# A change to a kernel

A Trainium2 kernel in raw Bass. Each change is traced through the code before it is run; then its result is given, and at the end why.

## The inputs

From the reference program:

~~~python
kernel_name = 'mk_prb_d2_jaxref_r8_5a176e'
~~~

The reference program's inputs, by name, type and shape:

~~~text
L0_attn_x: float32 [8, 256, 128]
L0_attn_norm_g: float32 [128]
L0_attn_norm_b: float32 [128]
L0_attn_f_Win: float32 [512, 128]
L0_attn_f_convw: float32 [256, 1, 4]
L0_attn_f_convb: float32 [256]
L0_attn_f_Wx: float32 [40, 256]
L0_attn_f_Wdt: float32 [256, 8]
L0_attn_f_bdt: float32 [256]
L0_attn_f_Alog: float32 [256, 16]
L0_attn_f_D: float32 [256]
L0_attn_f_Wout: float32 [128, 256]
L0_attn_b_Win: float32 [512, 128]
L0_attn_b_convw: float32 [256, 1, 4]
L0_attn_b_convb: float32 [256]
L0_attn_b_Wx: float32 [40, 256]
L0_attn_b_Wdt: float32 [256, 8]
L0_attn_b_bdt: float32 [256]
L0_attn_b_Alog: float32 [256, 16]
L0_attn_b_D: float32 [256]
L0_attn_b_Wout: float32 [128, 256]
L0_ffn_W1: float32 [8, 128, 512]
L0_ffn_b1: float32 [8, 512]
L0_ffn_W2: float32 [8, 512, 128]
L0_ffn_b2: float32 [8, 128]
L0_ffn_Wr: float32 [128, 8]
L0_ffn_br: float32 [8]
L0_ffn_gamma: float32 [128]
L0_ffn_beta: float32 [128]
L1_attn_norm1_w: float32 [128]
L1_attn_norm2_w: float32 [128]
L1_attn_g_wq: float32 [128, 128]
L1_attn_g_kv_down: float32 [128, 32]
L1_attn_g_k_up: float32 [32, 32]
L1_attn_g_v_up: float32 [32, 32]
L1_attn_g_wo: float32 [128, 128]
L1_attn_l_wq: float32 [128, 128]
L1_attn_l_wk: float32 [128, 32]
L1_attn_l_wv: float32 [128, 32]
L1_attn_l_wo: float32 [128, 128]
L1_ffn_Wg: float32 [128, 8]
L1_ffn_W1: float32 [8, 128, 512]
L1_ffn_W2: float32 [8, 512, 128]
~~~

## The kernel

This version passes the check below. Parts that the changes do not touch are left out, as marked.

~~~python
from contextlib import ExitStack
import concourse.bass as bass
from concourse import mybir
from concourse.bass import ds
F32 = mybir.dt.float32
BF16 = mybir.dt.bfloat16
F16 = mybir.dt.float16
U32 = mybir.dt.uint32
ALU = mybir.AluOpType
ACT = mybir.ActivationFunctionType
AX = mybir.AxisListType
P = 128
D = 128
SEQS, SEQ = 8, 256
TOK = SEQS * SEQ
TILES = TOK // P
INNER = 256
HALVES = INNER // P
# ... lines 19 to 21 left out
LN_EPS = 1e-5
RMS_EPS = 1e-6
EXPERTS = 8
HIDDEN = 512
CHUNKS = HIDDEN // P
HEADS, KV, HD = 16, 4, 8
# ... lines 28 to 32 left out
COLS = 512
PAIRS = TOK // COLS
# ... lines 35 to 43 left out
PAIRS0 = 2 * SEQS
# ... lines 45 to 47 left out
RING = 4
# ... lines 49 to 54 left out
SIGNALS = [
# ... lines 56 to 68 left out
    "bias_ready", "moe_bias", "e0_up", "e0_gelu", "e0_down", "e0_added", "ln0_step", "ln0_var", "ln0_pow", "ln0_added",
# ... lines 70 to 74 left out
    "turn_q", "turn_copied", "scores_ready", "probs_ready", "av_done", "den_done",
    "ones_ready", "av_copied", "out_ready",
]
def timeline():
# ... lines 79 to 94 stand in the diff
        if p == PAIRS0 - 1:
            readers += events("zero")
        if p % 2 and p < PAIRS0 - 1:
            readers += [("level0", p // 2, 0), ("level0", p // 2, 1)]
        readers += events(others.get(p, ""))
    readers += events("dt01 t0")
    order += events("t0")
    start = len(order)
# ... lines 103 to 124 left out
        before = rest[(ahead[n - 1] + 1 if n else 0):at]
        placed += [rest[at]] + before
    rest = placed + rest[ahead[-1] + 1:]
    for part in range(2):
        rest.insert(rest.index(("state", 2 * part)) + 1, ("level0", SEQS - 1, part))
    last = rest.index(("end",))
    rest[last:] = tail + events("A23 S23 B23 C23 T23")
    for g in range(PAIRS + 1, STEPS):
        for j, n in ((13, 2), (11, 1), (10, 0)):
            rest.insert(rest.index(("state", g * STATES + j)), ("n", g - PAIRS - 1, n))
    for j, n in ((7, 1), (5, 0)):
        rest.insert(rest.index(("state", (STEPS - 1) * STATES + j)), ("rms", n))
    return order, readers + rest
# ... lines 138 to 144 stand in the diff
    def put(at, *ev):
        slots.setdefault(at, []).append(ev)
    for b in range(2 * SEQS):
        for part, at in enumerate((-3, -2, 0)):
# ... lines 149 to 152 left out
    for G in range(GROUPS):
        for name, at in (("rms", -17), ("T", -14), ("L", -12), ("Q", -11), ("K", -9), ("sqr", -8), ("inv", -7), ("split", -6),
# ... lines 155 to 157 left out
    order, readers = [], []
# ... lines 159 to 202 left out
def build(nc, a, out):
    with ExitStack() as ctx:
        def sb(name, shape, dt=F32):
            return ctx.enter_context(nc.sbuf_tensor(name, shape, dt))
        sem = {name: ctx.enter_context(nc.semaphore(name)) for name in SIGNALS}
        ps = ctx.enter_context(nc.psum_tensor("ps", [P, 8, 512], F32))
        x_sb = sb("x_sb", [P, TILES, D])
        xn = sb("xn", [P, TILES, D])
        xm = sb("xm", [P, TILES, D])
        sq = sb("sq", [P, TILES, D])
        xnT = sb("xnT", [P, TOK])
        xmT = sb("xmT", [P, TOK])
        acc = sb("acc", [P, TILES, D])
# ... lines 216 to 224 left out
        l0 = ExitStack()
        def sb(name, shape, dt=F32):
            return l0.enter_context(nc.sbuf_tensor(name, shape, dt))
        w_in = sb("w_in", [P, 2, 2 * INNER])
# ... lines 229 to 235 stand in the diff
        dt = sb("dt", [P, 2, HALVES, COLS])
        dtu = sb("dtu", [P, 2, HALVES, COLS])
        dt_a = sb("dt_a", [P, COLS])
        bcx = sb("bcx", [XROWS + 1, COLS])
        row = sb("row", [P, 2 * HALVES, RANK + 1])
        dtuT = sb("dtuT", [P, COLS])
        bT = sb("bT", [P, 4, STATES])
        b_sb = sb("b_sb", [P, B_RING, COLS])
        c_sb = sb("c_sb", [P, C_RING, COLS])
        w_r = sb("w_r", [P, EXPERTS])
        br = sb("br", [SEQS, EXPERTS])
        b2 = sb("b2", [EXPERTS, D])
        gb = sb("gb", [P, 2, D])
        small = sb("small", [SEQS, 16, EXPERTS])
        iota8 = sb("iota8", [SEQS, EXPERTS])
        pooled = sb("pooled", [P, SEQS])
# ... lines 252 to 256 left out
        seqstat = sb("seqstat", [P, 2, 4, 2])
# ... lines 258 to 260 left out
        wbuf = e0.enter_context(nc.sbuf_tensor("wbuf", [P, RING, PACK], F32))
# ... lines 262 to 268 left out
        yg = sb("yg", [P, HALVES, COLS])
        l0.close()
        def sb(name, shape, dt=F32):
            return ctx.enter_context(nc.sbuf_tensor(name, shape, dt))
# ... lines 273 to 308 left out
        Y_BANK, SIDE_BANK = 4, 7
        DECAY_BANKS = (0, 1, 2)
        H_BANKS = (3, 6)
        PREP_BANK, TURN_BANK, AV_BANK = 6, 7, 4
        BACK_BANK = TURN_BANK
        side = ps[:, SIDE_BANK, :]
# ... lines 315 to 332 left out
        def seqs(t):
            return t.rearrange("p (b t) -> p b t", t=SEQ)
        @block.sync
        def _(sp):
# ... lines 337 to 348 left out
            sp.dma_start(br[:], a["br"].partition_broadcast(SEQS)).then_inc(sem["gate_weights_loaded"], 16)
            sp.dma_start(b2[:], a["b2"]).then_inc(sem["gate_weights_loaded"], 16)
            sp.dma_start(iota8[:], a["iota8"].partition_broadcast(SEQS)).then_inc(sem["gate_weights_loaded"], 16)
            sp.dma_start(gb[:, 0], a["gamma"].partition_broadcast(P)).then_inc(sem["gate_weights_loaded"], 16)
            sp.dma_start(gb[:, 1], a["beta"].partition_broadcast(P)).then_inc(sem["gate_weights_loaded"], 16)
# ... lines 354 to 359 left out
            def store_bc(g):
                sp.wait_ge(sem["side_free"], SIDE["x", g] + 1)
# ... lines 362 to 373 left out
            def load_l1():
                sp.wait_ge(sem["side_free"], SIDE["dt", STEPS - 1, 1] + 1)
# ... lines 376 to 397 left out
                sp.wait_ge(sem["out_ready"], k + 1)
                sp.dma_start(out.rearrange("(t p) d -> p t d", p=P)[:, rows], x_sb[:, rows]).then_inc(sem["out_stored"], 16)
            sp.wait_ge(sem["out_stored"], 4 * 16)
        @block.gpsimd
# ... lines 402 to 409 stand in the diff
                pool.wait_ge(sem["row_zeroed"], 2)
                pool.wait_ge(sem["consts_loaded"], 48)
                pool.tensor_copy(row[:, :, RANK:RANK + 1].rearrange("p (d h) n -> p d h n", d=2),
                                 par[:, :, :, TAPS + 1:TAPS + 2]).then_inc(sem["row_ready"], 1)
            bias_row()
            def scale_taps(i):
# ... lines 416 to 419 left out
                pool.tensor_tensor(w_tap[:, dr, :, cols_c], taps[:, dr, :, cols_c],
                                   w_in[:, dr, cols_c].unsqueeze(1).broadcast_to([P, TAPS, P]), ALU.mult).then_inc(sem["tap_ready"], 1)
            def second_level(k):
                rows = slice(0, 4) if k == 0 else slice(4, TILES)
                n = 3 * STAGE["V"]["V", 1, k]
                pool.wait_ge(sem["ln_pow"], STAGE["B"]["B", 0, 3 if k else 0] + 1)
# ... lines 426 to 429 left out
                pool.tensor_scalar(level[:, 0, rows], level[:, 1, rows], 1.0 / D, LN_EPS, ALU.mult, ALU.add).then_inc(sem["level_step"], 1)
# ... lines 431 to 447 left out
            def block_pow(k):
                rows = slice(4 * k, 4 * k + 4)
                pool.wait_ge(sem["m_sq"], k + 1)
                pool.tensor_scalar(stat[:, 0, rows], stat[:, 2, rows], 1.0 / D, LN_EPS, ALU.mult, ALU.add).then_inc(sem["m_step"], 1)
# ... lines 452 to 456 left out
            def first_rms_pow():
                pool.wait_ge(sem["q_sq"], 1)
                pool.tensor_scalar(level[:, 1, 0:GT], level[:, 2, 0:GT], 1.0 / D, RMS_EPS, ALU.mult, ALU.add).then_inc(sem["q_var"], 1)
                pool.wait_ge(sem["q_var"], 1)
                pool.tensor_tensor(level[:, 2, 0:GT], level[:, 1, 0:GT], halfc[:, 0:GT], ALU.pow).then_inc(sem["q_pow"], 1)
            for ev in MAIN_READERS:
# ... lines 463 to 466 left out
                elif ev[:2] == ("C", 1) and ev[2]:
                    rows = slice(4 * ev[2], 4 * ev[2] + 4)
                    pool.wait_ge(sem["level_ready"], 2)
                    pool.wait_ge(sem["ln_done"], STAGE["C"]["C", 0, 3] + 1)
                    pool.tensor_tensor(xm[:, rows], xn[:, rows], level[:, 2, rows].unsqueeze(2).broadcast_to([P, 4, D]), ALU.mult) \
                        .then_inc(sem["ln_done"], 1)
                elif ev[0] == "B":
                    rows = slice(4 * ev[2], 4 * ev[2] + 4)
                    pool.wait_ge(sem["ln_var"], STAGE["B"][ev] + 1)
# ... lines 476 to 498 left out
                elif ev[0] == "dt":
                    _, g, half = ev
                    n = HALVES * g + half
                    pool.wait_ge(sem["side_free"], SIDE[ev] + 1)
                    pool.wait_ge(sem["u_ready"], g + 1)
                    after(pool, "drive_ready", drives_before(STATES * HALVES * max(g - 1, 0)))
                    if g > 1:
                        pool.wait_ge(sem["side_ready"], SIDE["t", g - 2] + 1)
                    pool.tensor_tensor(dtu[:, g % 2, half], dt[:, g % 2, half], u_s[:, g % 2, half], ALU.mult) \
                        .then_inc(sem["dtu_ready"], 1)
                    if n == 0:
                        pool.wait_ge(sem["dtu_ready"], 1)
                        pool.wait_ge(sem["e0_down"], PAIRS0)
                        drive_half(0, 0)
                elif ev[0] == "level0" and ev[2] == (ev[1] == SEQS - 1):
                    b = ev[1]
                    pool.wait_ge(sem["ln0_var"], b + 1)
                    pool.tensor_tensor(seqstat[:, b % 2, 3], seqstat[:, b % 2, 2], halfc[:, 0:2], ALU.pow) \
                        .then_inc(sem["ln0_pow"], 1)
            times_c(ALL - 1, 1)
            rows = slice(TILES - 4, TILES)
            pool.wait_ge(sem["ln_var"], STAGE["B"]["B", 2, 3] + 1)
# ... lines 521 to 528 left out
        def _(act):
            act.preload_act_table_set("natural_log_exp_and_others")
            def norm_part(ev):
                kind, use, k = ev
                rows, toks = slice(4 * k, 4 * k + 4), slice(k * 512, (k + 1) * 512)
                if kind == "S":
                    act.wait_ge(sem["ln_centred"], STAGE["A"]["A", use, k] + 1)
                    act.activation(sq[:, rows], xm[:, rows], ACT.Square).then_inc(sem["ln_squared"], 1)
                elif kind == "T":
                    act.wait_ge(sem["ln_turned"], STAGE["T"][ev] + 1)
                    if use != 1:
                        act.activation(xnT[:, toks], ps[:, k], ACT.Copy).then_inc(sem["ln_copied"], 1)
                    else:
                        act.activation(xmT[:, toks], ps[:, 6], ACT.Identity,
                                       scale=cols[:, 0:1], bias=cols[:, 1:2]).then_inc(sem["ln_copied"], 1)
            def copy_taps(i):
                dr, half = divmod(i, HALVES)
                act.wait_ge(sem["taps_spread"], i + 1)
                act.activation(taps[:, dr, :, half * P:half * P + P], ps[:, 4 + i % 2].rearrange("p (k c) -> p k c", c=P), ACT.Copy) \
                    .then_inc(sem["taps_copied"], 1)
            def gelu(p):
                after(act, "e0_down", p - 1)
                for c in range(CHUNKS):
                    act.wait_ge(sem["e0_up"], 2 * p + c // 2 + 1)
                    act.activation(hT[:, p % 2, c], ps[:, 2 * (p % 2) + c // 2, (c % 2) * SEQ:(c % 2 + 1) * SEQ], ACT.Gelu,
                                   bias=wbuf[:, p % RING, HIDDEN + c:HIDDEN + c + 1]).then_inc(sem["e0_gelu"], 1)
            def side_part(ev):
                kind, g, half = (*ev, 0)[:3]
                dr = g // PAIRS
                act.wait_ge(sem["side_ready"], SIDE[ev] + 1)
                if kind == "u":
                    after(act, "u_ready", g)
                    act.activation(u_s[:, g % 2, half], side, ACT.Identity, bias=par[:, dr, half, TAPS:TAPS + 1]).then_inc(sem["side_free"], 1)
# ... lines 562 to 575 stand in the diff
                elif kind == "t":
                    act.activation(dtuT[:], side, ACT.Copy).then_inc(sem["side_free"], 1)
                elif kind == "x":
                    after(act, "bc_stored", 16 * g)
                    act.wait_ge(sem["row_zeroed"], 2)
                    act.activation(bcx[0:XROWS], ps[0:XROWS, SIDE_BANK], ACT.Copy).then_inc(sem["side_free"], 1)
                else:
                    n = HALVES * g + half
                    bank = dt_bank(g, half)
                    if n == 0:
                        act.preload_act_table_set("natural_log_exp_and_others")
                    if n == 1:
                        act.wait_ge(sem["side_free"], SIDE["dt", 0, 0] + 1)
                    act.activation(dt_a[:], bank, ACT.Abs).then_inc(sem["dt_abs"], 1)
                    act.wait_ge(sem["dt_abs"], n + 1)
# ... lines 591 to 596 stand in the diff
                act.wait_ge(sem["side_ready"], SIDE[ev] + 1)
                if g:
                    act.wait_ge(sem["side_ready"], SIDE["finish", g - 1] + 1)
                act.activation(yT[:, half], side, ACT.Copy).then_inc(sem["side_free"], 1)
            def state(N):
                g, j = N // STATES, N % STATES
                lo = 0 if g >= PAIRS else 1
                if j == 0:
                    act.wait_ge(sem["a_ready"], 1)
                for half in range(HALVES):
                    q = 2 * N + half
                    if j == 0:
                        act.wait_ge(sem["side_free"], SIDE["dt", g, half] + 1)
# ... lines 610 to 613 left out
                    act.activation(seqs(decay_bank(q))[:, :, lo:lo + SEQ - 1],
                                   seqs(dt[:, g % 2, half])[:, :, lo:lo + SEQ - 1],
                                   ACT.Exp, scale=negA[:, g // PAIRS, half, j:j + 1]).then_inc(sem["decay_ready"], 1)
                if N + 1 < ALL and turned(N + 1):
                    scale_drive(N + 1)
            def scale_drive(N):
                g, j, n = N // STATES, N % STATES, turned_before(N)
                if n == 0:
                    act.wait_ge(sem["e0_down"], PAIRS0)
                act.wait_ge(sem["side_free"], SIDE["t", g] + 1)
                act.wait_ge(sem["side_free"], SIDE["b", g] + 1)
# ... lines 625 to 633 left out
            def gate():
# ... lines 635 to 639 left out
            def copy_xt(ev):
                k = ev[1]
                act.wait_ge(sem["side_ready"], SIDE[ev] + 1)
                act.activation(xnT[:, k * 512:(k + 1) * 512], side, ACT.Copy).then_inc(sem["side_free"], 1)
            def route_exp(part):
                if part == 0:
                    act.wait_ge(sem["side_free"], SIDE["logits", 0] + 1)
# ... lines 647 to 649 left out
            def block_norm(k, step):
                ts = range(4 * k, 4 * k + 4)
                if step == 0:
                    act.wait_ge(sem["side_free"], SIDE["finish", PAIRS + k] + 1)
# ... lines 654 to 681 left out
            for ev in MAIN_READERS:
# ... lines 683 to 698 left out
                elif ev[0] == "first":
                    act.wait_ge(sem["level_ready"], 1)
                    act.wait_ge(sem["ln_done"], STAGE["C"]["C", 0, 0] + 1)
                    for t in range(4):
                        ins = act.activation(xm[:, t], xn[:, t], ACT.Copy, scale=level[:, 2, t:t + 1])
                    ins.then_inc(sem["ln_first"], 1)
                elif ev[0] == "w":
                    copy_taps(ev[1])
                elif ev == ("gate", 0):
# ... lines 708 to 713 stand in the diff
                    act.wait_ge(sem["consts_loaded"], 48)
                    act.activation(negA[:], par[:, :, :, TAPS + 3:], ACT.Exp).then_inc(sem["a_exp"], 1)
            def prepare(ev):
                kind, G = ev[0], ev[1]
# ... lines 718 to 720 left out
                if kind == "rms":
# ... lines 722 to 725 left out
                    else:
                        act.wait_ge(sem["ln_done"], STAGE["C"]["C", 2, k] + 1)
                    act.activation(sq[:, rows], (acc if l else xn)[:, rows], ACT.Square).then_inc(sem["rms_sq"], 1)
# ... lines 729 to 732 left out
                elif kind == "L":
                    act.wait_ge(sem["prep_ready"], PREP[ev] + 1)
                    act.activation(latT[:, cols_k], ps[0:LAT, PREP_BANK], ACT.Copy).then_inc(sem["prep_free"], 1)
                elif kind == "K":
# ... lines 737 to 739 left out
                    act.activation(v_ring[:, r, :, :, 0:HD],
                                   ps[:, PREP_BANK, 0:GT * 2 * KV * HD].rearrange("p (t c) -> p t c", t=GT)[:, :, KV * HD:]
                                   .rearrange("p t (g d) -> p t g d", d=HD), ACT.Copy).then_inc(sem["v_ready"], 1)
# ... lines 743 to 760 left out
                elif kind == "O1":
                    act.wait_ge(sem["prep_ready"], PREP[ev] + 1)
                    act.activation(xmT[:, cols_k], ps[:, PREP_BANK], ACT.Copy).then_inc(sem["prep_free"], 1)
# ... lines 764 to 816 left out
            def copy_av(n):
# ... lines 818 to 820 left out
                act.activation(avT[:, n % 2], ps[:, AV_BANK + n % 2], ACT.Copy).then_inc(sem["av_copied"], 1)
# ... lines 822 to 829 left out
        def _(dve):
# ... lines 831 to 836 left out
            def negate():
# ... lines 838 to 841 left out
                dve.wait_ge(sem["ln_copied"], STAGE["T"]["T", 1, PAIRS - 1] + 1)
                for q in FIRST_USE[0]:
                    zero_boundary(q, 0)
            def norm_part(ev):
                kind, use, k = ev
# ... lines 847 to 849 left out
                def over(t):
                    return t.unsqueeze(2).broadcast_to([P, 4, D])
# ... lines 852 to 855 left out
                        dve.wait_ge(sem["side_free"], SIDE["finish", PAIRS + k] + 1)
# ... lines 857 to 868 left out
                elif kind == "C" and use != 1:
                    dve.wait_ge(sem["ln_pow"], STAGE["B"]["B", use, k] + 1)
                    dve.wait_ge(sem["ln_centred"], STAGE["A"]["A", use, k] + 1)
                    dve.tensor_tensor(dst[:, rows], xm[:, rows], over(stat[:, 3, rows]), ALU.mult).then_inc(sem["ln_done"], 1)
            def side_part(ev):
                kind, g, half = (*ev, 0)[:3]
                dr = g // PAIRS
                if kind == "dt":
                    dve.wait_ge(sem["dt_ln"], HALVES * g + half + 1)
                    after(dve, "decay_ready", STATES * HALVES * (g - 1))
                    dve.scalar_tensor_tensor(out=dt[:, g % 2, half], in0=dt_bank(g, half), scalar=0.0, in1=dt_a[:],
                                             op0=ALU.max, op1=ALU.add).then_inc(sem["side_free"], 1)
            def scan(N, half):
# ... lines 882 to 895 left out
                dve.tensor_tensor_scan(h_of(q)[:, turn], decay_bank(q)[:, turn], source[:, turn], 0.0,
                                       ALU.mult, ALU.add).then_inc(sem["scan_done"], 1)
# ... lines 898 to 919 left out
            def gate_y(g):
                for half in range(HALVES):
                    dve.wait_ge(sem["y_added"], STATES * HALVES * (g + 1) - 1 + half)
                    if g:
                        dve.wait_ge(sem["side_ready"], SIDE["y", g - 1, half] + 1)
                    dve.tensor_tensor(yg[:, half], ps[:, Y_BANK + half], z_s[:, g % 2, half], ALU.mult) \
                        .then_inc(sem["gated"], 1)
            def finish(ev):
                g = ev[1]
                rows = slice(4 * (g % PAIRS), 4 * (g % PAIRS) + 4)
                dve.wait_ge(sem["side_ready"], SIDE[ev] + 1)
                if g >= PAIRS:
                    dve.wait_ge(sem["side_free"], SIDE["finish", g - PAIRS] + 1)
                else:
                    dve.wait_ge(sem["ln0_added"], SEQS)
                dve.tensor_tensor((x_sb if g >= PAIRS else acc)[:, rows], acc[:, rows],
                                  side.rearrange("p (t d) -> p t d", d=D), ALU.add).then_inc(sem["side_free"], 1)
            def gate():
                step = [0]
                def link(ins):
                    step[0] += 1
                    ins.then_inc(sem["gate_step"], 1)
                    dve.wait_ge(sem["gate_step"], step[0])
                s = small
                dve.wait_ge(sem["gate_weights_loaded"], 96)
                dve.wait_ge(sem["side_ready"], SIDE["gate", 0] + 1)
                dve.scalar_tensor_tensor(out=s[:, 0], in0=side[0:SEQS, 0:EXPERTS], scalar=1.0 / SEQ, in1=br[:],
                                         op0=ALU.mult, op1=ALU.add).then_inc(sem["side_free"], 1)
                dve.wait_ge(sem["side_free"], SIDE["gate", 0] + 1)
# ... lines 949 to 967 left out
                link(dve.tensor_tensor(s[:, 14], s[:, 12], s[:, 13], ALU.add))
                link(dve.tensor_tensor(wdiag[:], ident[0:SEQS, 0:SEQS].unsqueeze(2).broadcast_to([SEQS, SEQS, 2]),
                                       s[:, 11, 0:2].unsqueeze(1).broadcast_to([SEQS, SEQS, 2]), ALU.mult))
                assert step[0] == 14
            def gate_copy(k):
                dve.wait_ge(sem["side_ready"], SIDE["gate", k] + 1)
                if k == 1:
                    dve.tensor_copy(cwT[:], side[0:EXPERTS, 0:SEQS]).then_inc(sem["side_free"], 1)
                else:
                    dve.tensor_copy(cw[:], side[:, 0:2 * SEQS]).then_inc(sem["side_free"], 1)
            def residual():
# ... lines 979 to 985 stand in the diff
                    rows = slice(8 * k, 8 * k + 8)
                    dve.tensor_tensor(moe[:, rows].rearrange("p (b two) d -> p b two d", two=2),
                                      xn[:, rows].rearrange("p (b two) d -> p b two d", two=2),
                                      ps[:, 4 + k].rearrange("p (b d) -> p b d", d=D).unsqueeze(2).broadcast_to([P, 4, 2, D]),
                                      ALU.add).then_inc(sem["moe_bias"], 1)
                dve.wait_ge(sem["moe_bias"], 2)
            def pair(p):
                b, k = p // 2, p % 2
# ... lines 994 to 1005 stand in the diff
                st = seqstat[:, r]
                def over(t):
                    return t.unsqueeze(2).broadcast_to([P, 2, D])
                def link(k, ins):
                    ins.then_inc(sem["ln0_step"], 1)
                    dve.wait_ge(sem["ln0_step"], 8 * b + k)
                if second:
                    dve.wait_ge(sem["ln0_pow"], b + 1)
                    link(6, dve.tensor_tensor(c, c, over(st[:, 3]), ALU.mult))
                    link(7, dve.tensor_tensor(c, c, gb[:, 0].unsqueeze(1).broadcast_to([P, 2, D]), ALU.mult))
                    link(8, dve.tensor_tensor(c, c, gb[:, 1].unsqueeze(1).broadcast_to([P, 2, D]), ALU.add))
                    dve.tensor_tensor(acc[:, 2 * b:2 * b + 2], acc[:, 2 * b:2 * b + 2], c, ALU.add).then_inc(sem["ln0_added"], 1)
                    return
                dve.wait_ge(sem["e0_added"], p + 1)
# ... lines 1020 to 1024 left out
                dve.tensor_scalar(st[:, 2], st[:, 0], 1.0 / D, LN_EPS, ALU.mult, ALU.add).then_inc(sem["ln0_var"], 1)
            step = [0]
            def link(ins):
                step[0] += 1
                ins.then_inc(sem["r_dve"], 1)
                dve.wait_ge(sem["r_dve"], step[0])
# ... lines 1031 to 1033 left out
            def route_logits(part):
                ts = ROUTED[part]
                if part == 0:
                    dve.wait_ge(sem["side_ready"], SIDE["logits", 0] + 1)
                    logits = side
                else:
                    dve.wait_ge(sem["r_pe"], 2)
                    logits = side
                logits = logits[:, ts.start * EXPERTS:ts.stop * EXPERTS].rearrange("p (t e) -> p t e", e=EXPERTS)
                link(dve.tensor_reduce(rstat[:, 0, ts], logits, AX.X, ALU.max))
                ins = dve.tensor_tensor(route[:, 0, ts], logits, per_expert(rstat[:, 0, ts]), ALU.subtract)
                if part == 0:
                    ins.then_inc(sem["side_free"], 1)
                    dve.wait_ge(sem["side_free"], SIDE["logits", 0] + 1)
# ... lines 1048 to 1077 left out
            def rms_sums(G):
                rows = slice(GT * (G % 4), GT * (G % 4) + GT)
                dve.wait_ge(sem["rms_sq"], G)
                dve.tensor_reduce(stat[:, 0, rows], sq[:, rows], AX.X, ALU.add).then_inc(sem["rms_sum"], 1)
                dve.wait_ge(sem["rms_sum"], G)
                dve.tensor_scalar(stat[:, 2, rows], stat[:, 0, rows], 1.0 / D, RMS_EPS, ALU.mult, ALU.add) \
                    .then_inc(sem["rms_var"], 1)
            def rms_scale(G):
                rows = slice(GT * (G % 4), GT * (G % 4) + GT)
                dve.wait_ge(sem["rms_pow"], G)
                dve.tensor_tensor(xm[:, rows], (acc if G >= 4 else xn)[:, rows],
                                  stat[:, 3, rows].unsqueeze(2).broadcast_to([P, GT, D]), ALU.mult).then_inc(sem["rms_done"], 1)
            for ev in MAIN_READERS:
                if ev[0] == "state":
                    state(ev[1])
# ... lines 1093 to 1100 stand in the diff
                    finish(ev)
                elif ev == ("gate", 0):
                    gate()
                elif ev[0] == "gate":
# ... lines 1105 to 1107 left out
                elif ev[0] == "bias":
                    bias()
# ... lines 1110 to 1121 left out
            def prepare(ev):
# ... lines 1123 to 1132 left out
                elif kind == "Q":
# ... lines 1134 to 1136 left out
                    dve.tensor_tensor(rot[:, 0, 0:nq].rearrange("p (b c) -> p b c", b=2), q_ps.rearrange("p (b c) -> p b c", b=2),
                                      cos.unsqueeze(1).broadcast_to([P, 2, 2 * D]), ALU.mult).then_inc(sem["rope_a"], 1)
# ... lines 1139 to 1155 left out
                elif kind == "sqr":
# ... lines 1157 to 1162 left out
                    dve.tensor_scalar(norm[:, 1], norm[:, 0], 1.0 / HD, RMS_EPS, ALU.mult, ALU.add).then_inc(sem["qk_var"], 1)
# ... lines 1164 to 1167 left out
                elif kind == "split":
                    dve.wait_ge(sem["qk_hi"], 2 * G + 2)
                    dve.tensor_tensor(qs[:, r, :, 2:4], q_r.unsqueeze(2).broadcast_to([P, QH, 2, HD]), qs[:, r, :, 0:2],
                                      ALU.subtract).then_inc(sem["qk_split"], 1)
                    dve.tensor_tensor(ks[:, r, :, 1::2], k_r.unsqueeze(2).broadcast_to([P, KH, 2, HD]), ks[:, r, :, 0::2],
                                      ALU.subtract).then_inc(sem["qk_split"], 1)
                elif kind == "O2":
# ... lines 1175 to 1178 left out
                    if l:
                        dve.tensor_tensor(x_sb[:, rows], x_sb[:, rows], acc[:, rows], ALU.add).then_inc(sem["out_ready"], 1)
# ... lines 1181 to 1195 left out
            def copy_turned(b, part):
                dve.wait_ge(sem["turn_q"], TURN["turn", b, part] + 1)
                if part == 0:
                    after(dve, "scores_ready", 6 * (b - 1))
                    ins = dve.tensor_copy(kT[:, b % 2], ps[:, TURN_BANK, 0:SEQ])
                else:
                    ins = dve.tensor_copy(qT[:, b % 2, :, (part - 1) * P:part * P],
                                          ps[:, TURN_BANK].rearrange("p (j n) -> p j n", n=P))
                ins.then_inc(sem["turn_copied"], 1)
# ... lines 1205 to 1210 left out
            for e in range(EXPERTS):
                dve.wait_ge(sem["e_down"], e + 1)
                dve.tensor_copy(xe[:, :, e], ps[:, 4 + e % 2, 0:SEQ].rearrange("p (b c) -> p b c", c=CAP)).then_inc(sem["e_out"], 1)
# ... lines 1214 to 1221 left out
            dve.tensor_tensor(x_sb[:], x_sb[:], sq[:], ALU.add).then_inc(sem["x1_ready"], 1)
            def head_out(n):
# ... lines 1224 to 1230 left out
                dve.tensor_tensor(heads[:, n % TILES].rearrange("p (g j d) -> p g j d", g=KV, j=GROUP),
                                  o[:, :, :, 0:HD],
                                  den[:, n % 2].rearrange("p (g j) -> p g j", g=KV).unsqueeze(3)
                                  .broadcast_to([P, KV, GROUP, HD]), ALU.mult).then_inc(sem["turn_copied"], 1)
# ... lines 1235 to 1242 left out
        def _(pe):
# ... lines 1244 to 1246 left out
            def norm_part(ev):
                _, use, k = ev
                if (use, k) == (1, 0):
                    pe.wait_ge(sem["ln_first"], 1)
                else:
                    pe.wait_ge(sem["ln_done"], STAGE["C"]["C", use, k] + 1)
                if use == 2:
                    pe.wait_ge(sem["hc_ready"], own_before(HALVES * ALL))
                    pe.wait_ge(sem["gated"], HALVES * (STEPS - 1))
                if use == 1:
                    if k:
                        pe.wait_ge(sem["ln_copied"], STAGE["T"]["T", 1, k - 1] + 1)
                    else:
                        pe.wait_ge(sem["row_turned"], 1)
                bank = 6 if use == 1 else k
# ... lines 1262 to 1275 stand in the diff
                pe.wait_ge(sem["m_done"], k + 1)
                for t in range(4):
                    last = pe.transpose(side[:, t * P:(t + 1) * P], xn[:, 4 * k + t], ident[:])
                last.then_inc(sem["side_ready"], 1)
            def logits(part):
                pe.wait_ge(sem["l1_weights_loaded"], 13 * 16)
                if part == 0:
                    side_free(("logits", 0))
                else:
                    pe.wait_ge(sem["side_free"], SIDE["finish", STEPS - 1] + 1)
                    pe.wait_ge(sem["ln_copied"], STAGE["T"]["T", 2, TILES // 4 - 1] + 1)
# ... lines 1287 to 1289 left out
                last.then_inc(sem["r_pe"] if part else sem["side_ready"], 1)
# ... lines 1291 to 1298 left out
            def project(ev):
# ... lines 1300 to 1302 left out
                if ev == ("dt", 0, 1):
                    pe.wait_ge(sem["side_free"], SIDE["dt", 0, 0])
                    pe.wait_ge(sem["ln_copied"], STAGE["T"]["T", 1, PAIRS - 1] + 1)
                else:
                    side_free(ev)
                if kind == "u":
                    pe.wait_ge(sem["tap_ready"], HALVES * dr + half + 1)
                    pe.wait_ge(sem["ln_copied"], STAGE["T"]["T", 1, g % PAIRS] + 1)
# ... lines 1311 to 1321 left out
                elif kind == "b":
                    pe.wait_ge(sem["side_free"], SIDE["x", g] + 1)
# ... lines 1324 to 1329 left out
                elif kind == "z":
                    c = INNER + half * P
                    pe.wait_ge(sem["mamba_weights_loaded"], 64)
                    pe.wait_ge(sem["ln_copied"], STAGE["T"]["T", 1, g % PAIRS] + 1)
# ... lines 1334 to 1336 left out
                elif kind == "x":
                    pe.wait_ge(sem["u_ready"], g + 1)
# ... lines 1339 to 1341 left out
                else:
                    pe.wait_ge(sem["side_free"], SIDE["x", g] + 1)
                    last = pe.matmul(dt_bank(g, half), w_dt[DT_ROW:XROWS + 1, dr, half * P:(half + 1) * P],
                                     bcx[DT_ROW:XROWS + 1], start=True, stop=True)
                last.then_inc(sem["side_ready"], 1)
# ... lines 1347 to 1367 left out
            def turn_drive(N):
# ... lines 1369 to 1371 left out
                if N == 1:
                    pe.wait_ge(sem["side_free"], SIDE["dt", 0, 1] + 1)
                for t in range(4):
                    block = slice(t * P, (t + 1) * P)
                    last = pe.transpose(ps[:, H_BANKS[N % OWN_H], block], scaled[:, n % 2, block], ident[:])
                last.then_inc(sem["drive_turned"], 1)
            def add_y(N):
# ... lines 1379 to 1385 stand in the diff
                        for t in range(4):
                            block = slice(t * P, (t + 1) * P)
                            pe.matmul(ps[:, Y_BANK + half, block], u_s[:, g % 2, half, block], diagD[:, g // PAIRS, half],
                                      start=(t == 0), stop=True, skip_group_check=True)
# ... lines 1390 to 1402 left out
            def turn_y(ev):
# ... lines 1404 to 1408 left out
                last.then_inc(sem["side_ready"], 1)
            def finish(ev):
# ... lines 1411 to 1413 left out
                for t in range(4):
                    for half in range(HALVES):
                        last = pe.matmul(side[:, t * D:(t + 1) * D], yT[:, half, t * P:(t + 1) * P],
                                         w_out[:, g // PAIRS, half], start=(half == 0), stop=(half == HALVES - 1))
                last.then_inc(sem["side_ready"], 1)
# ... lines 1419 to 1432 stand in the diff
            def up(p):
                r, k = p % RING, p % 2
                x = xnT[:, p // 2 * SEQ:(p // 2 + 1) * SEQ]
                pe.wait_ge(sem[f"expert_loaded{r}"], 16 * (p // RING + 1))
                after(pe, "e0_gelu", CHUNKS * (p - 1))
                for c in range(CHUNKS):
                    last = pe.matmul(ps[:, 2 * k + c // 2, (c % 2) * SEQ:(c % 2 + 1) * SEQ],
# ... lines 1440 to 1442 left out
            def down(p):
                r, k = p % RING, p % 2
                bank = ps[:, 4 + k]
                after(pe, "e0_added", p - 1)
                if p == 0:
                    pe.wait_ge(sem["moe_bias"], 2)
                for t in range(2):
                    for c in range(CHUNKS):
                        if t == 0:
                            pe.wait_ge(sem["e0_gelu"], CHUNKS * p + c + 1)
                        last = pe.matmul(bank[:, t * D:(t + 1) * D], hT[:, k, c, t * P:(t + 1) * P],
                                         wbuf[:, r, HIDDEN + CHUNKS + c * D:HIDDEN + CHUNKS + (c + 1) * D],
# ... lines 1455 to 1461 stand in the diff
                                     b2[:], start=True, stop=True)
                last.then_inc(sem["bias_ready"], 1)
            for ev in MAIN:
# ... lines 1465 to 1571 left out
            def up(e):
                pe.wait_ge(sem[f"expert_loaded{e % RING}"], 16 * (PAIRS0 // RING + e // RING + 1))
# ... lines 1574 to 1712 left out
def constants():
# ... lines 1714 to 1718 left out
    for base in (1000000.0, 10000.0):
# ... lines 1720 to 1723 left out
        ropes.append([np.tile(t, (1, HEADS)).reshape(2, P, D).transpose(1, 0, 2).reshape(P, 2 * D) for t in (cos, sin)])
# ... lines 1725 to 1751 left out
~~~

## The check

Each version is built for the chip and then run in the instruction-level simulator with its race detector on. The run must end, and the outputs must be finite and agree with the reference within bounds. A version can fail by a data race, a semaphore race, a deadlock, NaN or inf, wrong values, a read of memory that it has not written, or a refusal by the build. The simulator fills memory that was never written with NaN and refuses most reads of bytes that still belong to an earlier tile.

## Change 1, to the kernel above

~~~diff
--- before.py
+++ after.py
@@ -79,16 +79,19 @@
     def events(words):
         names = [word.rstrip("0123456789") for word in words.split()]
         return [(name, *(int(c) for c in word[len(name):])) for name, word in zip(names, words.split())]
-    order = events("w0 w1 T00 T01 v0 T02 T03 pool0 gate0 T10 u00 w2 u01 gate1 up0 z00 w3 z01 gate2 bias")
-    readers = events("A00 S00 A01 S01 B00 A02 S02 w0 w1 B01 C00 V10 A03 S03 B02 p0 C01 T00 B03 p1 C02 T01 v0 C03 first0 T02 T03 pool0 gate0 T10 "
-                     "choose0 V11 C11 w2 p2 sum0 negate u00 u01 gate1 C12 z00 w3 p3 C13 z01 gate2 bias up0")
+    order = events("w0 w1 T00 T01 v0 T02 T03 gate0 T10 u00 w2 gate1 up0 w3 u01 bias up1 z00 z01 gate2")
+    readers = events("A00 S00 A01 S01 B00 A02 S02 w0 w1 B01 C00 V10 A03 S03 B02 p0 C01 T00 B03 p1 C02 T01 v0 pool0 C03 first0 pool1 T02 pool2 T03 pool3 gate0 T10 "
+                     "choose0 V11 C11 u00 w2 p2 sum0 gate1 negate hidden0 C12 w3 p3 C13 u01 bias z00 z01 gate2")
     tensor = {1: "T11", 2: "T12", 3: "T13", 4: "x0", 5: "b0", 14: "dt00", 15: "dt01"}
     others = {1: "T11", 2: "T12", 3: "T13", 4: "x0", 5: "b0", 10: "setup"}
     for p in range(PAIRS0):
-        if p + 1 < PAIRS0:
+        if 1 < p + 1 < PAIRS0:
             order.append(("up", p + 1))
         order += events(tensor.get(p, "")) + [("down", p)]
-        readers.append(("hidden", p))
+        if p:
+            readers.append(("hidden", p))
+        if p == 2:
+            readers += events("silu0")
         if p == PAIRS0 - 1:
             readers += events("dt00")
         readers.append(("down", p))
@@ -138,7 +141,7 @@
 ORDER, READERS = timeline()
 STAGE = {kind: {ev: n for n, ev in enumerate(ev for ev in (ORDER if kind == "T" else READERS) if ev[0] == kind)}
          for kind in "ASBCTV"}
-SIDE = {ev: n for n, ev in enumerate(ev for ev in ORDER if ev[0] in ("pool", "gate", "u", "z", "x", "dt", "b", "t", "y", "xt", "logits", "finish"))}
+SIDE = {ev: n for n, ev in enumerate(ev for ev in ORDER if ev[0] in ("gate", "u", "z", "x", "dt", "b", "t", "y", "xt", "logits", "finish"))}
 MAIN, MAIN_READERS = (evs[:evs.index(("end",))] for evs in (ORDER, READERS))
 def attention_timeline():
     slots = {}
@@ -229,7 +232,6 @@
         w_x = sb("w_x", [P, 2, HALVES, XROWS])
         w_dt = sb("w_dt", [P, 2, INNER])
         w_tap = sb("w_tap", [P, 2, TAPS, INNER])
-        ones1 = sb("ones1", [P, 1])
         w_out = sb("w_out", [P, 2, HALVES, D])
         u_s = sb("u_s", [P, 2, HALVES, COLS])
         z_s = sb("z_s", [P, 2, HALVES, COLS])
@@ -402,8 +404,6 @@
         def _(pool):
             pool.memset(halfc[:], -0.5).then_inc(sem["halfconst"], 1)
             pool.memset(ones8[:], 1.0).then_inc(sem["halfconst"], 1)
-            pool.memset(ones1[:], 1.0).then_inc(sem["halfconst"], 1)
-            pool.wait_ge(sem["halfconst"], 3)
             pool.memset(row[:], 0.0).then_inc(sem["row_zeroed"], 1)
             pool.memset(bcx[:], 1.0).then_inc(sem["row_zeroed"], 1)
             def bias_row():
@@ -562,14 +562,15 @@
                 elif kind == "z" and half == 0:
                     after(act, "gated", HALVES * (g - 1))
                     act.activation(z_s[:, g % 2, 0], side, ACT.Copy).then_inc(sem["side_free"], 1)
+                elif kind == "z" and g == 0:
+                    act.activation(z_s[:, 0, 1], side, ACT.Copy).then_inc(sem["side_free"], 1)
                 elif kind == "z":
                     act.activation(z_s[:, g % 2, 1], side, ACT.Silu).then_inc(sem["side_free"], 1)
                     act.wait_ge(sem["side_free"], SIDE["z", g, 0] + 1)
                     act.activation(z_s[:, g % 2, 0], z_s[:, g % 2, 0], ACT.Silu).then_inc(sem["z_ready"], 1)
                     act.wait_ge(sem["side_free"], SIDE["u", g, HALVES - 1] + 1)
                     act.activation(u_s[:, g % 2], u_s[:, g % 2], ACT.Silu).then_inc(sem["u_ready"], 1)
-                    if g:
-                        act.preload_act_table_set("natural_log_exp_and_others")
+                    act.preload_act_table_set("natural_log_exp_and_others")
                 elif kind == "b":
                     after(act, "drive_scaled", turned_before(STATES * g))
                     act.activation(bT[:].rearrange("p t n -> p (t n)"), side[:, 0:4 * STATES], ACT.Copy).then_inc(sem["side_free"], 1)
@@ -591,6 +592,10 @@
                     act.activation(dt_a[:], dt_a[:], ACT.Exp, scale=-1.0).then_inc(sem["dt_exp"], 1)
                     act.wait_ge(sem["dt_exp"], n + 1)
                     act.activation(dt_a[:], dt_a[:], ACT.Ln, bias=1.0).then_inc(sem["dt_ln"], 1)
+            def first_silu():
+                act.wait_ge(sem["side_free"], SIDE["z", 0, HALVES - 1] + 1)
+                act.activation(z_s[:, 0], z_s[:, 0], ACT.Silu).then_inc(sem["z_ready"], 1)
+                act.activation(u_s[:, 0], u_s[:, 0], ACT.Silu).then_inc(sem["u_ready"], 1)
             def copy_y(ev):
                 _, g, half = ev
                 act.wait_ge(sem["e0_added"], PAIRS0)
@@ -708,6 +713,8 @@
                     gate()
                 elif ev[0] == "choose":
                     choose()
+                elif ev[0] == "silu":
+                    first_silu()
                 elif ev[0] == "hidden":
                     gelu(ev[1])
                 elif ev[0] == "negate":
@@ -979,7 +986,6 @@
                 dve.wait_ge(sem["ln_done"], 4)
                 dve.tensor_tensor(acc[:], x_sb[:], xn[:], ALU.add).then_inc(sem["acc_added"], 1)
             def bias():
-                dve.wait_ge(sem["side_free"], SIDE["gate", 2] + 1)
                 dve.wait_ge(sem["acc_added"], 1)
                 dve.wait_ge(sem["bias_ready"], 1)
                 for k in range(2):
@@ -994,12 +1000,44 @@
                 r = b % 2
                 rows = moe[:, 2 * b:2 * b + 2]
                 m = yg[:, r, 0:SEQ].rearrange("p (t d) -> p t d", d=D)
+                if p == 0:
+                    dve.wait_ge(sem["side_free"], SIDE["gate", 2] + 1)
                 dve.wait_ge(sem["e0_down"], p + 1)
                 after(dve, "e0_added", p)
+                if p == PAIRS0 - 1:
+                    m = ps[:, 5, 0:2 * D].rearrange("p (t d) -> p t d", d=D)
                 dve.scalar_tensor_tensor(out=m if k else rows, in0=ps[:, 4 + k, 0:2 * D].rearrange("p (t d) -> p t d", d=D),
                                          scalar=cw[:, p:p + 1], in1=rows, op0=ALU.mult, op1=ALU.add) \
                     .then_inc(sem["e0_added"], 1)
+            def last_level0(second):
+                b, r = SEQS - 1, (SEQS - 1) % 2
+                m, q = (ps[:, 5, n * SEQ:(n + 1) * SEQ].rearrange("p (t d) -> p t d", d=D) for n in range(2))
+                c = yg[:, r, SEQ:2 * SEQ].rearrange("p (t d) -> p t d", d=D)
+                st = seqstat[:, r]
+                def over(t):
+                    return t.unsqueeze(2).broadcast_to([P, 2, D])
+                def link(k, ins):
+                    ins.then_inc(sem["ln0_step"], 1)
+                    dve.wait_ge(sem["ln0_step"], 8 * b + k)
+                if not second:
+                    dve.wait_ge(sem["e0_added"], PAIRS0)
+                    link(1, dve.tensor_reduce(st[:, 0], m, AX.X, ALU.add))
+                    link(2, dve.tensor_scalar(st[:, 1], st[:, 0], 1.0 / D, None, ALU.mult))
+                    link(3, dve.tensor_tensor(c, m, over(st[:, 1]), ALU.subtract))
+                    link(4, dve.tensor_tensor(m, m, over(st[:, 1]), ALU.subtract))
+                    link(5, dve.tensor_tensor(q, m, c, ALU.mult))
+                    link(6, dve.tensor_reduce(st[:, 0], q, AX.X, ALU.add))
+                    dve.tensor_scalar(st[:, 2], st[:, 0], 1.0 / D, LN_EPS, ALU.mult, ALU.add).then_inc(sem["ln0_var"], 1)
+                    return
+                dve.wait_ge(sem["ln0_pow"], b + 1)
+                link(7, dve.tensor_tensor(m, m, over(st[:, 3]), ALU.mult))
+                link(8, dve.tensor_tensor(m, m, gb[:, 0].unsqueeze(1).broadcast_to([P, 2, D]), ALU.mult))
+                link(9, dve.tensor_tensor(m, m, gb[:, 1].unsqueeze(1).broadcast_to([P, 2, D]), ALU.add))
+                dve.tensor_tensor(acc[:, 2 * b:2 * b + 2], acc[:, 2 * b:2 * b + 2], m, ALU.add).then_inc(sem["ln0_added"], 1)
             def level0(b, second):
+                if b == SEQS - 1:
+                    last_level0(second)
+                    return
                 p, r = 2 * b + 1, b % 2
                 m, c = (yg[:, r, n * SEQ:(n + 1) * SEQ].rearrange("p (t d) -> p t d", d=D) for n in range(2))
                 q = dt[:, 1, r, 0:SEQ].rearrange("p (t d) -> p t d", d=D)
@@ -1093,8 +1131,9 @@
                 elif ev[0] == "dt":
                     side_part(ev)
                 elif ev[0] == "pool":
-                    dve.wait_ge(sem["side_ready"], SIDE[ev] + 1)
-                    dve.tensor_copy(pooled[:], side[:, 0:SEQS]).then_inc(sem["side_free"], 1)
+                    k = ev[1]
+                    dve.wait_ge(sem["ln_turned"], STAGE["T"]["T", 0, k] + 1)
+                    dve.tensor_reduce(pooled[:, 2 * k:2 * k + 2], seqs(ps[:, k]), AX.X, ALU.add).then_inc(sem["pooled_ready"], 1)
                 elif ev[0] in "ASBCT":
                     norm_part(ev)
                 elif ev[0] == "finish":
@@ -1262,14 +1301,6 @@
                 for t in range(4):
                     last = pe.transpose(ps[:, bank, t * P:(t + 1) * P], (xm if use == 1 else xn)[:, 4 * k + t], ident[:])
                 last.then_inc(sem["ln_turned"], 1)
-                if use == 0:
-                    if k == 0:
-                        pe.wait_ge(sem["halfconst"], 3)
-                    for b in (2 * k, 2 * k + 1):
-                        for two in range(2):
-                            last = pe.matmul(side[:, b:b + 1], xn[:, 2 * b + two], ones1[:], start=(two == 0), stop=(two == 1))
-                    if k == 3:
-                        last.then_inc(sem["side_ready"], 1)
             def turn_xn(ev):
                 k = ev[1]
                 side_free(ev)
@@ -1379,7 +1410,7 @@
                 g = N // STATES
                 if N % STATES == 0:
                     if N == 0:
-                        pe.wait_ge(sem["e0_added"], PAIRS0)
+                        pe.wait_ge(sem["ln0_added"], SEQS)
                         pe.wait_ge(sem["diag_ready"], 4)
                     after(pe, "gated", HALVES * g)
                     for half in range(HALVES):
@@ -1419,14 +1450,14 @@
             def gate(ev):
                 side_free(ev)
                 if ev[1] == 0:
-                    pe.wait_ge(sem["side_free"], SIDE["pool", 0] + 1)
+                    pe.wait_ge(sem["pooled_ready"], PAIRS)
                     pe.wait_ge(sem["gate_weights_loaded"], 96)
                     last = pe.matmul(side[0:SEQS, 0:EXPERTS], pooled[:], w_r[:], start=True, stop=True)
                 elif ev[1] == 1:
                     pe.wait_ge(sem["gate_step"], 14)
                     last = pe.transpose(side[0:EXPERTS, 0:SEQS], small[:, 14], ident[0:SEQS, 0:SEQS])
                 else:
-                    pe.wait_ge(sem["halfconst"], 3)
+                    pe.wait_ge(sem["halfconst"], 2)
                     last = pe.matmul(side[:, 0:2 * SEQS], ones8[:], wdiag[:].rearrange("p b k -> p (b k)"),
                                      start=True, stop=True)
                 last.then_inc(sem["side_ready"], 1)
@@ -1455,7 +1486,7 @@
                                          start=(c == 0), stop=(c == CHUNKS - 1))
                 last.then_inc(sem["e0_down"], 1)
             def bias():
-                pe.wait_ge(sem["side_free"], SIDE["gate", 2] + 1)
+                pe.wait_ge(sem["side_free"], SIDE["gate", 1] + 1)
                 pe.wait_ge(sem["taps_copied"], 2 * HALVES)
                 for b in range(SEQS):
                     last = pe.matmul(ps[:, 4 + b // 4, (b % 4) * D:(b % 4 + 1) * D], cwT[:, b:b + 1].broadcast_to([EXPERTS, P]),
~~~

### Trace

1. Hunks in order.
- Timeline: pool0..pool3 become readers only. The side order becomes gate0, u00, gate1, u01, z00, z01, gate2. `up0`, `up1` and `hidden0` move early, and `silu0` follows `hidden` 2.
- `SIDE` drops "pool". SBUF `ones1`, its memset and the wait for `halfconst` 3 go.
- ACT: z(0,1) becomes a Copy, and `first_silu` does both Silus of g=0 with `z_ready` and `u_ready`.
- DVE: `bias` loses its gate2 wait and `pair(0)` gains it. `pair(15)` writes bank 5. `last_level0` is new. The pool event reduces `ps[:, k]` into `pooled` and increments `pooled_ready`.
- PE: the ones1 matmuls go. `add_y(0)` waits `ln0_added` 8. gate0 waits `pooled_ready` 4, gate2 waits `halfconst` 2, `bias` waits gate1.

2. Names. `pooled_ready` is used as a key of `sem`, built from `SIGNALS`. The diff adds no such string and the printed lines of that list do not hold it, but most of the list is left out. An absent name would be a KeyError; the deciding lines are unseen. `ones1` has no remaining printed use.

3. `halfconst` now reaches 2: halfc, then ones8. gate2 reads `ones8` after 2, so both memsets are complete. A wait for 3 elsewhere would hang, but the two printed ones are both gone.

4. Pooling. PE T0k puts tokens 512k..512k+511 in bank k, with D on partitions. `seqs(ps[:, k])` is [P, 2, 256]; reduced on X it gives [P, 2] in `pooled[:, 2k:2k+2]`, columns 0-1, 2-3, 4-5, 6-7. These are the sequence sums the ones1 matmuls made. One PSUM input and an fp32 SBUF output are legal. The wait `STAGE["T"]["T", 0, k] + 1` is 1, 2, 3, 4, and the matching transposes carry those increments.

5. Does anything overwrite banks 0..3 before these reads? PE gate0 waits `pooled_ready` 4 and precedes `up0` (banks 0, 1) and `up1` (banks 2, 3). The ACT copies must be over too. `u00` waits `ln_copied` for T10, which is 5, and ACT copied T00..T03 before it on a FIFO engine. `u00` precedes `up0` in PE order, so the writes are ordered and the `xnT` reads of up0 and up1 are as well.

6. Do ACT and DVE read one bank together? ACT's `act.activation(xnT[:, toks], ps[:, k], ACT.Copy)` and DVE's reduce both wait only for `ln_turned` k+1. Nothing orders them. The Trainium skill (PSUM page) says that ScalarE read against VectorE read in one bank and quadrant raises a collision on silicon. The check names a PSUM bank conflict, but whether its detector counts two reads is not printed. In the attention part ACT reads the v part of `PREP_BANK` at "K", with the DVE side left out. This remains an open risk, not a write-read race.

7. Start-up order, looking for a cycle. DVE pool0 comes after C02 and needs T00, which needs C00. pool1 follows C03 and needs T01; pool2 and pool3 need T02 and T03, whose C events are already done on DVE. PE then runs gate0 (SIDE 0). DVE `gate` releases side. PE runs T10, then u00 (SIDE 1, taps from p0), w2, and gate1 (SIDE 2, `gate_step` 14, side freed by ACT u00). ACT reaches u00 after T10 and waits on nothing later in PE order in the printed lines. DVE reaches gate1 after sum0; `negate` then waits on ACT work behind u00 and w2, while PE and ACT move without DVE.

8. ACT `hidden0` waits `e0_up` 1, 2 from `up0`, issued right after gate1. ACT w3 and u01 come after it, and PE w3 and u01 after up0. PE `bias` waits `taps_copied` 4, which ACT w3 gives, and side_free 3 for `cwT`. DVE `bias` then reads banks 4 and 5. `up1` calls `after(pe, "e0_gelu", 0)`, which asks nothing. PE runs z00 (4), z01 (5), gate2 (6). ACT frees 4 and 5, and DVE after bias frees 6. No cycle.

9. Did `bias` lose protection? It reads `cwT`, made by gate1; `cw` is first read in `pair(0)`, after the moved wait for gate2. `down(0)` waits `moe_bias` 2 before bank 4 is rewritten. Closed by these lines.

10. Expert loop. At p=0, `1 < 1` is false, so no duplicate up1; p=1 adds up2; p=14 adds up15. `hidden` 0 appears once, then 1..15. `up(2)` needs 4 gelus (hidden0), `up(15)` needs 56.

11. Silu. z00 goes to `z_s[:, 0, 0]` and z01 to `z_s[:, 0, 1]` by Copy. `first_silu` waits side_free 6, which also covers u00 and u01. It gives `z_ready` 1 and `u_ready` 1 as before. PE x0 sits in p=4, behind up5. up5 needs hidden3, and silu0 precedes hidden3 on ACT. ACT needs nothing later on PE than T11 by then, which is ahead of up5. The else branch for g=0 is now unreachable, so its unconditional preload leaves g≥1 alone, and dt n=0 preloads its own set.

12. `pair(15)`: k=1, in0 and out are both `ps[:, 5, 0:256]`, in1 is SBUF `moe`. The in-place elementwise op has one PSUM input, and the output is fp32. `down(15)` is complete by `e0_down` 16.

13. `last_level0` counts: earlier sequences leave `ln0_step` at 56, since the second part ends with link 8. Links 1..6 give 57..62, and links 7..9 give 63..65, each met by its own increment. q is columns 256:512, m 0:256. `m * c` has one PSUM and one SBUF input. c is m minus mean, computed before m is changed, so q is the square. `st[:, 0]` is reread only after its link. Gamma and beta then match the ordinary path. Pool's pow at ("level0", 7, 1) waits `ln0_var` 8.

14. Bank 5 next goes to `add_y(0)`, which waits `ln0_added` 8, issued after the last read of m. That closes the new PSUM lifetime.

15. Can that wait deadlock? The second part stands after ("state", 2) on DVE. PE is therefore stuck in add_y(0) until DVE finishes states 0, 1, 2. Those need drives, perhaps `turn_drive(1)` or `turn_drive(2)`, and free product buffers. If PE issues a needed `turn_drive` behind add_y(0), it hangs. The placement and `turned` are left out, so this cannot be settled. The printed `N == 1` wait suggests that drives are prepared ahead, but does not prove it.

16. Weighing. Arithmetic, counts and PSUM write ordering hold. Open risks are the unordered ACT and DVE reads of banks 0..3, the PE wait in `add_y(0)` against state 2, and the unseen `pooled_ready` entry. The riskiest new access is DVE's use of bank 5 as scratch, closed by `pe.wait_ge(sem["ln0_added"], SEQS)`. A pass is the likelier forecast, with a hang or bank conflict as the alternatives.

Verdict before the run: it passes the check (chance of passing: 66 in 100).

### Result

The version failed with a data race.

~~~text
PsumBankConflict: PSUM bank conflict (core 0): DVE READ(ps) and the earlier Activation READ(ps) both use PSUM bank 0, partitions 0-31, and nothing orders them: the earlier instruction is Activation instruction #7 and engine DVE is only synchronized with Activation instructions through #6.
Prior Instruction I-2183 : ACT Activation wait:S[ln_turned]>=1 out=[dt.float32@xnT_set:[[2048, 128], [1, 512]]] in=[dt.float32@ps_set:[[4096, 128], [1, 512]], 0, 1, 0] func=ActivationFunctionType.Copy  update:S[ln_copied]++1
Current Instruction I-4710 : DVE TensorReduce wait:S[ln_turned]>=1 out=[dt.float32@pooled_set:[[8, 128], [1, 2]]] in=[dt.float32@ps_set:[[4096, 128], [256, 2], [1, 256]]] op=AluOpType.add axis=AxisListType.X  update:S[pooled_ready]++1
~~~

## Trying a fix

Step 6 found this fault: I-4710 is the DVE pool0 reduce of bank 0, I-2183 the ACT copy, both waiting only for `ln_turned` 1. The same gap spans `ps[:, k]` for k = 0..3; each reduce needs its copy's `ln_copied` increment, numbered by the same STAGE entry.

~~~diff
--- before.py
+++ after.py
@@ -1134,4 +1134,5 @@
                     k = ev[1]
                     dve.wait_ge(sem["ln_turned"], STAGE["T"]["T", 0, k] + 1)
+                    dve.wait_ge(sem["ln_copied"], STAGE["T"]["T", 0, k] + 1)
                     dve.tensor_reduce(pooled[:, 2 * k:2 * k + 2], seqs(ps[:, k]), AX.X, ALU.add).then_inc(sem["pooled_ready"], 1)
                 elif ev[0] in "ASBCT":
~~~

`ln_copied` 1 to 4 place each reduce behind the ACT copy of its own bank, and T00..T03 precede pool0..pool3 in `readers`, so ACT needs no later DVE work in the printed lines. `first0` needs C00 and level work likely placed earlier. The remaining risk is the open one of step 15, `add_y(0)` waiting for `ln0_added` 8, or another bank conflict hidden by this early stop. A pass is the likelier result. Chance of passing: 84 in 100.

The patched version passed the check.

The pass confirms that with `ln_copied` k+1 waited for, the reduces of banks 0 to 3 no longer conflict with the ACT copies, and that no deadlock follows; it was not run on a chip. This cures the fault and keeps the pooling on DVE. It gives up the overlap of copy and reduce on one bank. The `ln_turned` wait kept before it adds no order. The forecast's placing of the level work before `first0` rests on left-out lines. No other printed place needs the same mend.

## Why change 1 failed

The deciding rule is on the Trainium skill's PSUM page, and the run bears it out: two engines that use one bank and quadrant at the same time collide, read against read included, and the check reports the pair when nothing orders them.

In the earlier kernel DVE did not read banks 0 to 3 for pooling. PE summed into `side`, and DVE copied that after `side_ready`, so in the printed lines ACT's copy was the only read of the turned tokens in each bank.

On a chip. An overlap raises `PSUM_COLLISION`, status 1004, and colliding readers mostly get wrong data, so it would do harm there too (not run).

The trace in hindsight. Step 6 found the exact pair and wrote "Nothing orders them", then left it as "an open risk, not a write-read race" because whether the detector "counts two reads is not printed". The PSUM page states that reads against reads are included, so the step should have ended as the finding. It also says that the check names a PSUM bank conflict; the printed check names only a data race, and it is the result that reports the bank conflict as one. Its aside on `PREP_BANK` leaned on left-out lines and decided nothing.

Step 16 put this certain lack of ordering level with two unseen matters, and named bank 5 as the riskiest access. "PSUM write ordering" held, but read ordering did not.

Steps 2 and 15 closed neither doubt. The failing run reached a reduce that updates `pooled_ready`, so the name exists. The patched version leaves the `ln0_added` wait in `add_y(0)` unchanged and does not hang. The recounted values in steps 5, 8, 10, 11 and 13 stand.

To carry over. When a change gives one bank and quadrant of PSUM a second user on another engine, a reader included, look for waits, direct or through a chain, that order the two uses with each other; a common wait on the PE producer does not.
